# Graph-attention kernel: ordering of the attention-score scratch between groups, with semaphore naming tidied

A Trainium2 kernel in raw Bass, reviewed for correctness before it was run.

## The reference

~~~python
import numpy as np
import jax
import jax.numpy as jnp
def _softmax(x, axis=-1):
    return jax.nn.softmax(x, axis=axis)
def _gelu(x):
    return jax.nn.gelu(x, approximate=True)
def _silu(x):
    return jax.nn.silu(x)
def _sigmoid(x):
    return jax.nn.sigmoid(x)
def _layernorm(x, axis=-1, eps=1e-05):
    m = jnp.mean(x, axis=axis, keepdims=True)
    v = jnp.var(x, axis=axis, keepdims=True)
    return (x - m) / jnp.sqrt(v + eps)
def _scatter_add(tgt, idx, src, axis=0):
    return tgt.at[idx].add(src)
def _segment_sum(src, seg, n):
    return jax.ops.segment_sum(src, seg, n)
kernel_name = 'mk_gnn_preln_d1_gnn_r32_e59da9'
def setup_inputs(seed: int=0):
    np.random.seed(seed)
    _w = jnp.asarray
    def _rec_inputs():
        import jax
        import jax.numpy as jnp
        _gk = jax.random.key(seed)
        x = -0.0003713 + 1 * jax.random.normal(jax.random.fold_in(_gk, 1), (50000, 128), jnp.float32)
        src = jax.random.randint(jax.random.fold_in(_gk, 2), (25000,), 0, 50000, jnp.int32)
        dst = jax.random.randint(jax.random.fold_in(_gk, 3), (25000,), 0, 50000, jnp.int32)
        _o = jnp.argsort(dst, stable=True)
        src = src[_o]
        dst = dst[_o]
        edge_type_64 = jax.random.randint(jax.random.fold_in(_gk, 12), (25000,), 0, 64, jnp.int32)
        return (x, src, dst, edge_type_64)
    x, src, dst, edge_type_64 = _rec_inputs()
    def _L0_gnn_setup():
        import jax, jax.numpy as jnp
        import numpy as np
        N_HOPS = 3
        N_ENTITIES = 3125
        EMB = 128
        N_EDGES = 18750
        N_REL = 64
        key = jax.random.key(seed)
        k1, k2, k3, k4, k5, k6 = jax.random.split(key, 6)
        entity_emb = jax.random.normal(k1, (N_ENTITIES, EMB), dtype=jnp.float32)
        edge_emb = jax.random.normal(k2, (N_REL, EMB), dtype=jnp.float32)
        q_w = jax.random.normal(k3, (EMB, EMB), dtype=jnp.float32) * (1.0 / np.sqrt(EMB))
        k_w = jax.random.normal(k4, (EMB, EMB), dtype=jnp.float32) * (1.0 / np.sqrt(EMB))
        edge_index = jax.random.randint(k5, (2, N_EDGES), 0, N_ENTITIES, dtype=jnp.int64)
        edge_type = jax.random.randint(k6, (N_EDGES,), 0, N_REL, dtype=jnp.int64)
        return {'entity_emb': entity_emb, 'edge_emb': edge_emb, 'q_w': q_w, 'k_w': k_w, 'edge_index': edge_index, 'edge_type': edge_type, 'mess_dropout': 0}
    _L0_gnn_all = _L0_gnn_setup()
    _L0_gnn_in = {k: v for k, v in _L0_gnn_all.items() if k in ('edge_emb', 'q_w', 'k_w')}
    del _L0_gnn_all
    return {'x': x, 'src': src, 'dst': dst, 'edge_type_64': edge_type_64, 'L0_gnn_edge_emb': _L0_gnn_in['edge_emb'], 'L0_gnn_q_w': _L0_gnn_in['q_w'], 'L0_gnn_k_w': _L0_gnn_in['k_w']}
def reference(x, src, dst, edge_type_64, L0_gnn_edge_emb, L0_gnn_q_w, L0_gnn_k_w):
    import jax
    import jax.numpy as jnp
    def _L0_gnn_ref(entity_emb, edge_emb, q_w, k_w, edge_index, edge_type, mess_dropout):
        import jax, jax.numpy as jnp
        import numpy as np
        N_HOPS = 3
        N_ENTITIES = 3125
        EMB = 128
        N_EDGES = 18750
        N_REL = 64
        head = edge_index[0]
        tail = edge_index[1]
        rel = edge_emb[edge_type]
        n = entity_emb.shape[0]
        agg = entity_emb
        out = jnp.zeros_like(entity_emb)
        for _ in range(N_HOPS):
            h = agg[head]
            t = agg[tail]
            left = h @ q_w
            right = jnp.tanh(rel * t @ k_w)
            att = jnp.sum(left * right, axis=1)
            seg_max = jax.ops.segment_max(att, head, num_segments=n)
            e = jnp.exp(att - seg_max[head])
            seg_sum = jax.ops.segment_sum(e, head, num_segments=n)
            w = e / seg_sum[head]
            msg = w[:, None] * rel * t
            summed = jax.ops.segment_sum(msg, head, num_segments=n)
            cnt = jax.ops.segment_sum(jnp.ones_like(att), head, num_segments=n)
            agg = summed / jnp.maximum(cnt, 1.0)[:, None]
            norm = jnp.linalg.norm(agg, axis=1, keepdims=True)
            agg = agg / jnp.maximum(norm, 1e-12)
            out = out + agg + entity_emb
        return out
    edge_index = jnp.stack([src, dst])
    h = jnp.maximum(_layernorm(x, axis=-1), 0.0)
    x = x + _L0_gnn_ref(h, L0_gnn_edge_emb, L0_gnn_q_w, L0_gnn_k_w, edge_index, edge_type_64, 0)
    return x
_drawn_inputs = setup_inputs
def setup_inputs(seed=0):
    import zlib
    import numpy as np
    out = dict(_drawn_inputs(seed))
    spreads = {}
    factors = {}
    for name, (base, spread) in spreads.items():
        noise = np.random.default_rng([zlib.crc32(name.encode()), seed]).standard_normal(out[name].shape)
        drawn = base * np.exp(spread * noise) if base else spread * noise
        out[name] = jnp.asarray(drawn.astype(out[name].dtype))
    for name, factor in factors.items():
        out[name] = (out[name] * factor).astype(out[name].dtype)
    return out
~~~

## The kernel before

This version failed with a data race:

~~~text
RaceCondition: Single-core race (core 0)
WRITE(junk) without proper synchronization with prior op WRITE(junk) which is DVE instruction #2152, but this WRITE is only synchronized with DVE instructions through #2149.
Prior Instruction I-9575 : DVE TensorScalarPtr wait:S[s_zz]>=49 out=[dt.float32@junk_set:[[512, 128], [1, 128]], dt.float32@att_set+192:[[200, 128], [1, 1]]] in=[dt.float32@ps4_set:[[512, 128], [1, 128]], 1, dt.float32@hr_set:[[2048, 128], [1, 128]]] op0=AluOpType.mult reverse0=False op1=AluOpType.mult reverse1=False apply_transpose=False is_tensor_scalar_addr=False is_scalar_tensor_tensor=True is_tensor_tensor_scan=False negate_second_output=False 
Current Instruction I-9580 : DVE TensorScalarPtr wait:S[s_zz]>=50 out=[dt.float32@junk_set:[[512, 128], [1, 128]], dt.float32@att_set+196:[[200, 128], [1, 1]]] in=[dt.float32@ps5_set:[[512, 128], [1, 128]], 1, dt.float32@hr_set+512:[[2048, 128], [1, 128]]] op0=AluOpType.mult reverse0=False op1=AluOpType.mult reverse1=False apply_transpose=False is_tensor_scalar_addr=False is_scalar_tensor_tensor=True is_tensor_tensor_scan=False negate_second_output=False 
~~~

Parts that the change does not touch are left out, as marked.

~~~python
from contextlib import ExitStack
import concourse.bass as bass
from concourse import mybir
F32 = mybir.dt.float32
I32 = mybir.dt.int32
U8 = mybir.dt.uint8
ALU = mybir.AluOpType
ACT = mybir.ActivationFunctionType
N, E, D, NREL = 50000, 25000, 128, 64
HOPS = 3
R = 125
NT = E // R
P = 128
NS = NT * P
Q = NT // 2
GT = 4
NG = NT // GT
NP = NG // 2
TS = 6
RS = 4
SC = 256
LOGN = 15
DC = 8
DROWS = P * DC
ND = -(-N // DROWS)
BIG = 3.0e38
EPS = 1e-5
PADKEY = 65536.0
NOSEG = 200.0
NTYPES_PAD = 64.0
LN_SUM, LN_DIF, LN_Q, LN_D2, LN_V, LN_VE, LN_Y, LN_A, LN_RS, LN_NB = range(10)
RSQRT_BITS = 1597463007.0
NPH = LOGN - 8
ZC = 1000
NZ = N * D // (P * ZC)
def gnn_kernel(nc, x, src, dst, etype, edge_emb, q_w, k_w, out):
    ctx = ExitStack()
    with ctx:
        def sb(name, shape, dt=F32):
            return ctx.enter_context(nc.sbuf_tensor(name, shape, dt))
        def sem(name):
            return ctx.enter_context(nc.semaphore(name))
        def dram(name, shape, dt=F32):
            return nc.dram_tensor(name, shape, dt, kind="Internal").ap()
# ... lines 45 to 50 left out
        acc_d = dram("acc_d", [NG, P, GT * D])
        agg_d = [dram(f"agg{k}_d", [NG, P, GT * D]) for k in range(HOPS - 1)]
        rt = sb("rt", [P, NT, D])
        segbc = sb("segbc", [P, NT, P], U8)
        tr = sb("tr", [P, TS * GT, D])
        xr = sb("xr", [P, TS * GT, D])
        relr = sb("relr", [P, RS * GT, D])
        hr = sb("hr", [P, RS * GT, D])
# ... lines 59 to 78 left out
        lid8 = sb("lid8", [Q, 2, P], U8)
        ty8 = sb("ty8", [Q, 2, P], U8)
        gcol = sb("gcol", [Q, 2, 2])
        rows = sb("rows", [1, 8, NT])
        G_, GN, WGF, WGB, GNEG, GNNEG, WGFN, WGBN = range(8)
        lcol = sb("lcol", [P, NT])
        hidx = sb("hidx", [P, NT], I32)
        tidx = sb("tidx", [P, NT], I32)
        lidx = sb("lidx", [P, NT], I32)
        mfl = sb("mfl", [P, 2, NT])
        invc = sb("invc", [P, NT])
        att = sb("att", [P, NT])
        wcol = sb("wcol", [P, NT])
        wfl = sb("wfl", [P, NT, 2])
        bcg = sb("bcg", [P, 3, NT])
        nrm = sb("nrm", [P, 2, 4, 2 * GT])
        flat = rt[:, :, :].rearrange("p n f -> p (n f)")
        kbuf = [flat[:, i * SC:(i + 1) * SC] for i in range(2)]
        kT = [flat[:, (2 + i) * SC:(3 + i) * SC] for i in range(2)]
        vbuf = flat[:, 4 * SC:5 * SC]
        vT = flat[:, 5 * SC:6 * SC]
        swapm = flat[:, 6 * SC:6 * SC + 128]
        swapd = flat[:, 7 * SC:7 * SC + 128]
        raws = [flat[:, (8 + i) * SC:(9 + i) * SC].bitcast(I32) for i in range(3)]
        sgn = [flat[:, (11 + i) * SC:(12 + i) * SC] for i in range(8)]
        pbits = sb("pbits", [P, 9], I32)
        sgnp = sb("sgnp", [P, 9])
        qw = flat[:, 19 * SC:19 * SC + D]
        def early(k, w, dt=F32):
            v = flat[0:Q, (20 + k) * SC:(20 + k) * SC + 2 * w]
            return (v if dt == F32 else v.bitcast(dt)).rearrange("p (b r) -> p b r", b=2)
        hp = early(0, R + 2)
        vl = early(1, R)
        vi = early(2, R, I32)
        ti = early(3, R, I32)
        LH, LT, LS, LL, LF, LB = range(6)
        lx = [early(4 + k, P) for k in range(6)]
        relf = relr[0:Q, :, :].rearrange("p n f -> p (n f)")
        def lin(k, w):
            return relf[:, k * SC:k * SC + 2 * w].rearrange("p (b r) -> p b r", b=2)
        seg_x, seg_xf, seg_xb, seg_f, seg_b = (lin(k, R) for k in range(5))
        wlin = lin(5, P)
        fxr = relf[:, 6 * SC:8 * SC].rearrange("p (b k f) -> p b k f", b=2, k=2)
        thf = thT[0:1, :, :].rearrange("p n f -> p (n f)")
        whrow = thf[:, 0:NT]
        rscan = [thf[:, (1 + k) * NT:(2 + k) * NT] for k in range(2)]
        rcar = [thf[:, (3 + k) * NT:(4 + k) * NT] for k in range(2)]
        rtTf = rtT[:, :, :].rearrange("p n f -> p (n f)")
        scT = rtTf[:, 0:2 * NT].rearrange("p (k n) -> p k n", k=2)
        cT = rtTf[:, 2 * NT:4 * NT].rearrange("p (k n) -> p k n", k=2)
        zeros = thT[:, :, :].rearrange("p n f -> p (n f)")[:, 0:ZC]
        xd = [hr[:, w * DC:(w + 1) * DC, :] for w in range(2)]
        hd = ohT[:, :, :].rearrange("p u (t f) -> p (u t) f", f=D)
        ps = [ctx.enter_context(nc.psum_tensor(f"ps{i}", [P, GT, D], F32)) for i in range(8)]
        def bank(k):
            return ps[k][:, :, :].rearrange("p n f -> p (n f)")
        s_ld = sem("s_ld")
        s_cl = sem("s_cl")
        s_const = sem("s_const")
        s_zero = sem("s_zero")
        s_z = sem("s_z")
        s_qT = sem("s_qT")
        s_qTs = sem("s_qTs")
        s_dve = sem("s_dve")
        s_srt = sem("s_srt")
        s_xp = sem("s_xp")
        s_go = sem("s_go")
        s_idx = sem("s_idx")
        s_wr = sem("s_wr")
        s_rd = sem("s_rd")
        s_bc = sem("s_bc")
        s_seg = sem("s_seg")
        s_segp = sem("s_segp")
        s_exp = sem("s_exp")
        s_expd = sem("s_expd")
        s_wf = sem("s_wf")
        s_part = sem("s_part")
        s_fix = sem("s_fix")
        s_cy = sem("s_cy")
        s_t = [sem(f"s_t{r}") for r in range(TS)]
        s_ln = sem("s_ln")
        s_lh = sem("s_lh")
        s_ty = [sem(f"s_ty{u}") for u in range(2)]
        s_oh = sem("s_oh")
        s_rel = sem("s_rel")
        s_rele = sem("s_rele")
        s_rs = [sem(f"s_rs{r}") for r in range(RS)]
        s_rl = [sem(f"s_rl{r}") for r in range(RS)]
        s_ac = sem("s_ac")
        s_as = [sem(f"s_as{r}") for r in range(TS)]
        s_cl2 = [sem(f"s_lc{r}") for r in range(TS)]
        s_rt = sem("s_rt")
        s_rtT = sem("s_rtT")
        s_rtTs = sem("s_rtTs")
        s_rg = sem("s_rg")
        s_th = sem("s_th")
        s_zz = sem("s_zz")
        s_att = sem("s_att")
        s_w = sem("s_w")
        s_T = sem("s_T")
        s_sq = sem("s_sq")
        s_nr = sem("s_nr")
        s_ag = sem("s_ag")
        s_cs = sem("s_cs")
        s_fl = [sem(f"s_fl{r}") for r in range(RS)]
        s_sc = [sem(f"s_sc{r}") for r in range(RS)]
        s_xd = [sem(f"s_xd{u}") for u in range(2)]
        s_od = [sem(f"s_od{u}") for u in range(2)]
        s_dln = sem("s_dln")
        s_dh = sem("s_dh")
        s_do = sem("s_do")
        s_pace = sem("s_pace")
        block = ctx.enter_context(nc.Block())
        def tiles(g):
            return slice(g * GT, (g + 1) * GT)
        def ring(buf, g, n):
            return buf[:, (g % n) * GT:(g % n + 1) * GT, :]
        def flat2(ap):
            return ap.rearrange("p n f -> p (n f)")
        def uses(g, n):
            return g // n + 1
        full = [uses(NG - 1 - (NG - 1 - r) % n, n) for n in (1,) for r in (0,)]
        def slot_total(r, n):
            return len(range(r, NG, n))
        def t_value(h, g):
            r = g % TS
            if h == 0:
                return 2 * GT * 16 * uses(g, TS)
            return (2 + h - 1) * GT * 16 * slot_total(r, TS) + GT * 16 * uses(g, TS)
        dense_at = {}
        c = 0
        for ph, every, most in (("S0", 4, 13), ("E1", 4, 12), ("S1", 4, 13), ("E2", 4, 11)):
            for k in range(most):
                dense_at[ph, k * every] = c
                c += 1
        assert c == ND
        def dense_rows(a, c):
            r0 = min(c * DROWS, N - DROWS)
            return a[r0:r0 + DROWS, :].rearrange("(p j) f -> p j f", p=P)
        @block.sync
        def _(sp):
            sp.wait_ge(s_zero, 1)
            for t, a in zip(raws, (src, dst, etype)):
                sp.dma_start(t[0:Q, 0:2 * R], a[0:E].rearrange("(p c) -> p c", c=2 * R)).then_inc(s_ld, 16)
            sp.dma_start(qw, q_w[:, :]).then_inc(s_cl, 16)
            sp.dma_start(kw[:, :], k_w[:, :]).then_inc(s_cl, 16)
            sp.dma_start(emb[:, :], edge_emb[:, :]).then_inc(s_cl, 16)
            sp.wait_ge(s_go, 1)
            sp.dma_start(hs_d[0:1].rearrange("(a b) -> a b", a=1), minus1[:, :]).then_inc(s_wr, 16)
            sp.dma_start(hs_d[1:32769].rearrange("(p c) -> p c", c=SC), kbuf[0]).then_inc(s_wr, 16)
            sp.dma_start(vs_d.rearrange("(p c) -> p c", c=SC), vbuf).then_inc(s_wr, 16)
            sp.wait_ge(s_wr, 48)
            hs_v = bass.AP(tensor=hs_d.tensor, offset=0, ap=[[R, Q], [R * Q, 2], [1, R + 2]])
            sp.dma_start(hp, hs_v).then_inc(s_rd, 16)
            sp.dma_start(vl, vs_d[0:E].rearrange("(b q r) -> q b r", b=2, r=R)).then_inc(s_rd, 16)
            sp.wait_ge(s_go, 2)
            sp.dma_start(typ_d.rearrange("(b q r) -> q b r", b=2, r=P), ty8[:, :, :]).then_inc(s_wr, 16)
            sp.wait_ge(s_go, 3)
            sp.dma_start(lid_d.rearrange("(b q r) -> q b r", b=2, r=P), lid8[:, :, :]).then_inc(s_wr, 16)
            sp.wait_ge(s_wr, 80)
            def load_types(g):
                if g >= 2:
                    sp.wait_ge(s_oh, g - 1)
                sp.dma_start(typ[0:NREL, g % 2, :],
                             typ_d[g * GT * P:(g + 1) * GT * P].rearrange("(a b) -> a b", a=1).broadcast_to([NREL, GT * P])
                             ).then_inc(s_ty[g % 2], 16)
            load_types(0)
            load_types(1)
            sp.dma_start(segbc[:, :, :].rearrange("p n f -> p (n f)"),
                         lid_d[:].rearrange("(a b) -> a b", a=1).broadcast_to([P, NS])).then_inc(s_bc, 16)
            for k in range(NP + 1):
                if k < NP - 1:
                    load_types(2 * k + 2)
                    load_types(2 * k + 3)
                if k > 0:
                    for g in (2 * k - 2, 2 * k - 1):
                        sp.wait_ge(s_ac, g + 1)
                        sp.dma_start(acc_d[g], flat2(ring(xr, g, TS))).then_inc(s_as[g % TS], 16)
                if k < NP:
                    for g in (2 * k, 2 * k + 1):
                        sp.wait_ge(s_rele, g + 1)
                        sp.dma_start(rel_d[g], flat2(ring(relr, g, RS))).then_inc(s_rs[g % RS], 16)
            for r in range(RS):
                sp.wait_ge(s_rs[r], 16 * slot_total(r, RS))
            for r in range(TS):
                sp.wait_ge(s_as[r], 16 * slot_total(r, TS))
            def load_x(c):
                if c >= ND:
                    return
                if c >= 2:
                    sp.wait_ge(s_od[c % 2], 16 * (c // 2))
                sp.dma_start(xd[c % 2], dense_rows(x, c)).then_inc(s_xd[c % 2], 16)
            def store_out(c):
                sp.wait_ge(s_do, c + 1)
                if c == ND - 1:
                    sp.wait_ge(s_od[(c - 1) % 2], 16 * ((c - 1) // 2 + 1))
                sp.dma_start(dense_rows(out, c), xd[c % 2]).then_inc(s_od[c % 2], 16)
            def dense(ph, s):
                if (ph, s - 2) in dense_at:
                    store_out(dense_at[ph, s - 2])
                if (ph, s) in dense_at:
                    load_x(dense_at[ph, s] + 1)
            for h in range(HOPS):
                c0 = h * NG
                if h > 0:
                    sp.wait_ge(s_cs, 16 * NG * h)
                    def load_rel(g):
                        if g < NG:
                            if g >= RS:
                                sp.wait_ge(s_rt, c0 + g - RS + 1)
                            sp.dma_start(flat2(ring(relr, g, RS)), rel_d[g]).then_inc(s_rl[g % RS], 16)
                    def load_agg(g):
                        if g < NG:
                            if g >= TS:
                                sp.wait_ge(s_att, c0 + g - TS + 1)
                            sp.dma_start(flat2(ring(xr, g, TS)), agg_d[h - 1][g]).then_inc(s_cl2[g % TS], 16)
                    for g in range(3):
                        load_rel(g)
                        load_agg(g)
                    load_rel(3)
                    for s in range(NG + 3):
                        if s < NG:
                            load_agg(s + 3)
                            load_rel(s + 4)
                        dense(f"E{h}", s)
                sp.wait_ge(s_fix, h + 1)
                for k in range(2):
                    for b in range(2):
                        sp.dma_start(rt[R + k:R + k + 1, b * Q:(b + 1) * Q, :], fxr[:, b, k, :]).then_inc(s_cy, 16)
                if h < HOPS - 1:
                    if h == 0:
                        load_x(0)
                    for s in range(NG + 2):
                        if s < NG:
                            sp.wait_ge(s_ag, c0 + s + 1)
                            sp.dma_start(agg_d[h][s], flat2(rt[:, tiles(s), :])).then_inc(s_cs, 16)
                        dense(f"S{h}", s)
                else:
                    sp.wait_ge(s_cy, 64 * HOPS)
                    for g in range(NG):
                        if g >= RS:
                            sp.wait_ge(s_ag, c0 + g - RS + 1)
                        sp.dma_start(flat2(ring(xr, g, RS)), acc_d[g]).then_inc(s_fl[g % RS], 16)
                        sp.dma_start(flat2(ring(tr, g, RS)), agg_d[0][g]).then_inc(s_fl[g % RS], 16)
                        sp.dma_start(flat2(ring(relr, g, RS)), agg_d[1][g]).then_inc(s_fl[g % RS], 16)
            for r in range(RS):
                sp.wait_ge(s_sc[r], HOPS * 16 * GT * slot_total(r, RS))
            for u in range(2):
                sp.wait_ge(s_od[u], 16 * len(range(u, ND, 2)))
        @block.gpsimd
        def _(pool):
            G = nc.gpsimd
            def pool_wait(sem_, value):
                pool.wait_ge(sem_, value)
                pool.sem_inc(s_pace, 1)
            G.memset(ident[:, :], 1.0).then_inc(s_const, 1)
            G.iota(pcol[:, :], pattern=[[0, 1]], base=0, channel_multiplier=1,
                   allow_small_or_imprecise_dtypes=True).then_inc(s_const, 1)
            pool.wait_ge(s_const, 2)
            G.affine_select(ident[:, :], ident[:, :], pattern=[[1, P]], base=0, channel_multiplier=-1,
                            compare_op=ALU.is_equal, fill=0.0).then_inc(s_const, 1)
            for k in range(1, 8):
                G.iota(sgn[k], pattern=[[0, SC >> (k + 1)], [-2, 2], [0, 1 << k]], base=1, channel_multiplier=0,
                       allow_small_or_imprecise_dtypes=True).then_inc(s_const, 1)
            G.iota(pbits[:, 8:9], pattern=[[0, 1]], base=0, channel_multiplier=1).then_inc(s_const, 1)
            def fetch(buf, g, t, table, idx, done):
                G.indirect_dma_start(out=buf[:, (g % TS) * GT + t, :], out_offset=None, in_=table[:, :],
                                     in_offset=bass.IndirectOffsetOnAxis(ap=idx[:, g * GT + t:g * GT + t + 1], axis=0)
                                     ).then_inc(done, 16)
            pool_wait(s_idx, 1)
            for g in range(NG):
                if g >= TS:
                    pool_wait(s_rt, g - TS + 1)
                    pool_wait(s_as[g % TS], 16 * (g // TS))
                for t in range(GT):
                    fetch(tr, g, t, x, tidx, s_t[g % TS])
                    fetch(xr, g, t, x, hidx, s_t[g % TS])
            pool_wait(s_z, 16 * NZ)
            for h in range(HOPS):
                c0 = h * NG
                if h > 0:
                    for r in range(RS):
                        pool_wait(s_sc[r], 16 * GT * slot_total(r, RS) * h)
                    for g in range(NG):
                        if g >= TS:
                            pool_wait(s_rt, c0 + g - TS + 1)
                        for t in range(GT):
                            fetch(tr, g, t, ntab_d, tidx, s_t[g % TS])
                if h == HOPS - 1:
                    for u in range(2):
                        pool_wait(s_od[u], 16 * len(range(u, ND, 2)))
                for g in range(NG):
                    pool_wait(s_ag, c0 + g + 1)
                    for t in range(GT):
                        G.indirect_dma_start(out=(out if h == HOPS - 1 else ntab_d)[:, :],
                                             out_offset=bass.IndirectOffsetOnAxis(ap=lidx[:, g * GT + t:g * GT + t + 1], axis=0),
                                             in_=rt[:, g * GT + t, :], in_offset=None, bounds_check=N - 1,
                                             oob_is_err=False).then_inc(s_sc[g % RS], 16)
        @block.vector
        def _(dve):
            V = nc.vector
            class Chain:
                at = 0
                def note(self, ins):
                    self.at = self.at + 1
                    ins.then_inc(s_dve, 1)
# ... lines 385 to 432 left out
            def dense_out(c):
                dve.wait_ge(s_dh, c + 1)
                V.scalar_tensor_tensor(flat2(xd[c % 2]), flat2(hd), 3.0, flat2(xd[c % 2]), ALU.mult, ALU.add).then_inc(s_do, 1)
            def dense(ph, s, between=()):
                if (ph, s - 2) in dense_at:
# ... lines 438 to 526 left out
            ch.note(V.tensor_scalar(seg_x, gf[:, :, :], -1.0, 1.0, ALU.mult, ALU.add))
            ch(V.memset(seg_xf, 1.0))
            ch.note(V.memset(seg_x[:, :, 0:1], 0.0))
            ch(V.memset(seg_xf[:, :, 0:1], 0.0))
            ch(V.tensor_tensor_scan(seg_f.rearrange(fl2), seg_xf.rearrange(fl2), seg_x.rearrange(fl2), 0.0, ALU.mult, ALU.add))
            ch.note(V.tensor_copy(lx[LS][:, :, 0:R], seg_f))
            ch.note(V.memset(lx[LS][:, :, R:R + 1], 0.0))
            ch.note(V.tensor_copy(lx[LS][:, :, R + 1:R + 2], seg_f[:, :, R - 1:R]))
            ch(V.memset(lx[LS][:, :, R + 2:P], NOSEG))
            V.tensor_copy(lid8[:, :, :], lx[LS]).then_inc(s_go, 1)
            ch.note(V.scalar_tensor_tensor(lx[LL][:, :, 0:R], gb[:, :, :], PADKEY, cur, ALU.mult, ALU.add))
            ch.note(V.tensor_tensor(lx[LF][:, :, 0:R], cur, first.to_broadcast([Q, 2, R]), ALU.is_equal))
            ch(V.tensor_tensor(lx[LB][:, :, 0:R], cur, last_.to_broadcast([Q, 2, R]), ALU.is_equal))
            ch.note(V.memset(gf[:, :, 0:1], 0.0))
            ch(V.memset(gb[:, :, R - 1:R], 0.0))
            ch.note(V.tensor_scalar(gfn[:, :, :], gf[:, :, :], BIG, -BIG, ALU.mult, ALU.add))
            ch(V.tensor_scalar(gbn[:, :, :], gb[:, :, :], BIG, -BIG, ALU.mult, ALU.add))
            to_pe()
            row = bank(4)[0:1, :]
            dve.wait_ge(s_z, 16 * NZ)
            ch.note(V.tensor_copy(rows[:, G_, :], row[:, 0:NT]))
            ch(V.tensor_copy(whrow, row[:, NT:2 * NT]))
            ch.note(V.tensor_copy(rows[:, GN, 0:NT - 1], rows[:, G_, 1:NT]))
            ch(V.memset(rows[:, GN, NT - 1:NT], 0.0))
            ch.note(V.tensor_tensor(rows[:, WGF, :], rows[:, G_, :], whrow, ALU.mult))
            ch(V.tensor_tensor(rows[:, WGB, :], rows[:, GN, :], whrow, ALU.mult))
            for a, b in ((G_, GNEG), (GN, GNNEG), (WGF, WGFN), (WGB, WGBN)):
                ch.note(V.tensor_scalar(rows[:, b, :], rows[:, a, :], BIG, -BIG, ALU.mult, ALU.add))
            ch.join()
            to_pe()
            ch.note(V.tensor_copy(lcol[:, :], bank(1)[:, 0:NT]))
            ch.note(V.tensor_copy(lidx[:, :], bank(1)[:, NT:2 * NT]))
            ch.note(V.tensor_copy(mfl[:, :, :].rearrange("p k n -> p (k n)"), bank(2)[:, 0:2 * NT]))
            ch.note(V.tensor_copy(bcg[:, 0:2, :].rearrange("p k n -> p (k n)"), bank(5)[:, 0:2 * NT]))
            ch(V.tensor_copy(bcg[:, 2, :], bank(6)[:, 0:NT]))
            def whole_segments(add, xin):
                op0, op1 = (ALU.mult, ALU.add) if add else (ALU.add, ALU.max)
                GFt, GBt = (gf, gb) if add else (gfn, gbn)
                rg, rgn, rwf, rwb = (G_, GN, WGF, WGB) if add else (GNEG, GNNEG, WGFN, WGBN)
                none = 0.0 if add else -BIG
                fl, bl = (lambda t: t.rearrange(fl2)), (lambda t: t.rearrange(fl2)[:, ::-1])
                ch.note(V.tensor_copy(seg_xf, xin))
                ch.note(V.tensor_copy(seg_xb, xin))
                ch.note(V.tensor_tensor_scan(fl(seg_f), fl(GFt[:, :, :]), fl(xin), none, op0, op1))
                ch(V.tensor_tensor_scan(bl(seg_b), bl(GBt[:, :, :]), bl(xin), none, op0, op1))
                to_pe()
                ch.note(V.tensor_tensor_scan(rscan[0], rows[:, rwf, :], row[:, 0:NT], none, op0, op1))
                ch.note(V.tensor_tensor_scan(rscan[1][:, ::-1], rows[:, rwb, ::-1], row[:, NT:2 * NT][:, ::-1], none, op0, op1))
                ch.note(V.memset(rcar[0][:, 0:1], none))
                ch.note(V.memset(rcar[1][:, NT - 1:NT], none))
                ch.join()
                ch.note(V.tensor_tensor(rcar[0][:, 1:NT], rows[:, rg, 1:NT], rscan[0][:, 0:NT - 1], op0))
                ch(V.tensor_tensor(rcar[1][:, 0:NT - 1], rows[:, rgn, 0:NT - 1], rscan[1][:, 1:NT], op0))
                to_pe()
                car = bank(4)[0:Q, :]
                ch.note(V.tensor_tensor(seg_xf[:, :, 0], xin[:, :, 0], car[:, 400:402], op1))
                ch(V.tensor_tensor(seg_xb[:, :, R - 1], xin[:, :, R - 1], car[:, 402:404], op1))
                ch.note(V.tensor_tensor_scan(fl(seg_f), fl(GFt[:, :, :]), fl(seg_xf), none, op0, op1))
                ch(V.tensor_tensor_scan(bl(seg_b), bl(GBt[:, :, :]), bl(seg_xb), none, op0, op1))
                ch(V.tensor_tensor(seg_f, seg_f, seg_b, op1))
                if add:
                    ch(V.tensor_tensor(seg_f, seg_f, xin, ALU.subtract))
            ch(V.memset(seg_x, 1.0))
            whole_segments(True, seg_x)
            ch(V.tensor_scalar(seg_f, seg_f, 1.0, None, ALU.max))
            ch.note(V.reciprocal(wlin[:, :, 0:R], seg_f))
            ch(V.memset(wlin[:, :, R:P], 1.0))
            to_pe()
            ch(V.tensor_copy(invc[:, :], bank(0)[:, 0:NT]))
            def types_hot(g):
                dve.wait_ge(s_ty[g % 2], 16 * (g // 2 + 1))
                if g >= 2:
                    dve.wait_ge(s_rel, g - 1)
                V.tensor_scalar(ohT[0:NREL, g % 2, :], typ[0:NREL, g % 2, :], pcol[0:NREL, :], None, ALU.is_equal).then_inc(s_oh, 1)
            def product(h, g):
                if h == 0:
                    dve.wait_ge(s_lh, g // 2 + 1)
                    dve.wait_ge(s_rele, g + 1)
                else:
                    dve.wait_ge(s_t[g % TS], t_value(h, g))
                    dve.wait_ge(s_rl[g % RS], 16 * ((h - 1) * slot_total(g % RS, RS) + uses(g, RS)))
                V.tensor_tensor(rt[:, tiles(g), :], ring(tr, g, TS), ring(relr, g, RS), ALU.mult).then_inc(s_rt, 1)
            def base_rows(g):
                V.scalar_tensor_tensor(flat2(ring(xr, g, TS)), flat2(ring(hr, g, RS)), 3.0, flat2(ring(xr, g, TS)),
                                       ALU.mult, ALU.add).then_inc(s_ac, 1)
            def scores(h, g):
                left, n = (hr, RS) if h == 0 else (xr, TS)
                def score(t):
                    if t == 0:
                        dve.wait_ge(s_zz, h * NG + g + 1)
                        if h > 0:
                            dve.wait_ge(s_cl2[g % TS], 16 * ((h - 1) * slot_total(g % TS, TS) + uses(g, TS)))
                    ins = V.scalar_tensor_tensor(junk[:, t, :], ps[4 + g % 2][:, t, :], 1.0, left[:, (g % n) * GT + t, :],
                                                 ALU.mult, ALU.mult, accum_out=att[:, g * GT + t:g * GT + t + 1])
                    if t == GT - 1:
                        ins.then_inc(s_att, 1)
                return [lambda t=t: score(t) for t in range(GT)]
            for h in range(HOPS):
                c0 = h * NG
                if h == 0:
                    for k in range(NP + 1):
                        between = []
                        if k < NP:
                            for g in (2 * k, 2 * k + 1):
                                dve.wait_ge(s_t[g % TS], t_value(0, g))
                                for t in range(GT):
                                    j = (g % TS) * GT + t
                                    ch.note(V.bn_stats(stats[:, (g % 2) * GT + t, :], tr[:, j, :]))
                                    ch.note(V.bn_stats(stats[:, (2 + g % 2) * GT + t, :], xr[:, j, :]))
                            ch.join()
                        if k > 0:
                            between += [lambda g=g: product(0, g) for g in (2 * k - 2, 2 * k - 1)]
                        if k < NP:
                            between += [lambda g=g: types_hot(g) for g in (2 * k, 2 * k + 1)]
                        if k > 0:
                            between += [lambda g=g: base_rows(g) for g in (2 * k - 2, 2 * k - 1)]
                            for g in (2 * k - 2, 2 * k - 1):
                                between += scores(0, g)
                        if k < NP:
                            layer_norm(stats, lns, 4 * GT, s_ln, between)
                        else:
                            for work in between:
                                work()
                else:
                    for s in range(NG + 3):
                        if s < NG:
                            product(h, s)
                        dense(f"E{h}", s, scores(h, s - 3) if s >= 3 else ())
                dve.wait_ge(s_att, c0 + NG)
                to_pe()
                ch(V.tensor_copy(seg_x, ps[4][0:Q, 0:2, 0:R]))
                whole_segments(False, seg_x)
                V.tensor_tensor(seg_x, seg_x, seg_f, ALU.subtract).then_inc(s_exp, 1)
                dve.wait_ge(s_expd, h + 1)
                whole_segments(True, seg_x)
                ch(V.reciprocal(seg_f, seg_f))
                ch.note(V.tensor_tensor(wlin[:, :, 0:R], seg_x, seg_f, ALU.mult))
                ch.note(V.memset(wlin[:, :, R:R + 2], 1.0))
                ch(V.memset(wlin[:, :, R + 2:P], 0.0))
                to_pe()
                ch(V.tensor_copy(wcol[:, :], bank(0)[:, 0:NT]))
                ch.note(V.tensor_tensor(wfl[:, :, 0], wcol[:, :], mfl[:, 0, :], ALU.mult))
                V.tensor_tensor(wfl[:, :, 1], wcol[:, :], mfl[:, 1, :], ALU.mult).then_inc(s_wf, 1)
                dve.wait_ge(s_part, h + 1)
                part = bank(4)[:, 0:2 * NT].rearrange("p (n k) -> p k n", k=2)
                ch.note(V.tensor_tensor_scan(scT[:, 0, :], bcg[:, 0, :], part[:, 1, :], 0.0, ALU.mult, ALU.add))
                ch.note(V.tensor_tensor_scan(scT[:, 1, ::-1], bcg[:, 1, ::-1], part[:, 0, ::-1], 0.0, ALU.mult, ALU.add))
                ch.note(V.memset(cT[:, 0, 0:1], 0.0))
                ch(V.memset(cT[:, 1, NT - 1:NT], 0.0))
                ch.note(V.tensor_tensor(cT[:, 0, 1:NT], bcg[:, 2, 1:NT], scT[:, 0, 0:NT - 1], ALU.mult))
                ch(V.tensor_tensor(cT[:, 1, 0:NT - 1], bcg[:, 2, 1:NT], scT[:, 1, 1:NT], ALU.mult))
                to_pe()
                V.tensor_copy(fxr.rearrange("p b k f -> p (b k) f"), ps[5][0:Q, :, :]).then_inc(s_fix, 1)
                if h == 0:
                    dve.wait_ge(s_bc, 16)
                def weights(g):
                    if g >= 2:
                        dve.wait_ge(s_T, c0 + g - 1)
                    for t in range(GT):
                        n = g * GT + t
                        ins = V.tensor_scalar(rtT[:, (g % 2) * GT + t, :], segbc[:, n, :], lcol[:, n:n + 1], wcol[:, n:n + 1],
                                              ALU.is_equal, ALU.mult)
                    ins.then_inc(s_w, 1)
                def aggregate(k):
                    u = k % 2
                    dve.wait_ge(s_nr, h * NP + k + 1)
                    ch(V.tensor_scalar(nrm[:, u, 1, :], nrm[:, u, 1, :], 1e-12, None, ALU.max))
                    ch(V.reciprocal(nrm[:, u, 2, :], nrm[:, u, 1, :]))
                    ch(V.tensor_tensor(nrm[:, u, 3, :], nrm[:, u, 2, :], invc[:, 2 * k * GT:2 * (k + 1) * GT], ALU.mult))
                    for g in (2 * k, 2 * k + 1):
                        sc = nrm[:, u, 3, (g % 2) * GT:(g % 2 + 1) * GT].unsqueeze(2).to_broadcast([P, GT, D])
                        if h < HOPS - 1:
                            V.tensor_tensor(rt[:, tiles(g), :], ps[g % 4][:, :, :], sc, ALU.mult).then_inc(s_ag, 1)
                        else:
                            ch(V.tensor_tensor(rt[:, tiles(g), :], ps[g % 4][:, :, :], sc, ALU.mult))
                            dve.wait_ge(s_fl[g % RS], 48 * uses(g, RS))
                            ch(V.tensor_tensor(rt[:, tiles(g), :], rt[:, tiles(g), :], ring(xr, g, RS), ALU.add))
                            ch(V.tensor_tensor(rt[:, tiles(g), :], rt[:, tiles(g), :], ring(tr, g, RS), ALU.add))
                            V.tensor_tensor(rt[:, tiles(g), :], rt[:, tiles(g), :], ring(relr, g, RS), ALU.add).then_inc(s_ag, 1)
                for k in range(NP + 1):
                    if k < NP:
                        weights(2 * k)
# ... lines 709 to 715 left out
        def _(act):
            A = nc.scalar
# ... lines 718 to 746 left out
            for h in range(HOPS):
                if h == 0:
                    act.wait_ge(s_z, 16 * NZ)
                    for k in range(NP + 1):
# ... lines 751 to 755 left out
                        if k < NP:
                            act.wait_ge(s_ln, k + 1)
                            if k >= 2:
                                act.wait_ge(s_att, 2 * k - 2)
                            for g in (2 * k, 2 * k + 1):
                                relu_rows(lns, (g % 2) * GT, ring(tr, g, TS), ring(tr, g, TS), GT)
                                ins = relu_rows(lns, (2 + g % 2) * GT, ring(xr, g, TS), ring(hr, g, RS), GT)
                            ins.then_inc(s_lh, 1)
                            for g in (2 * k, 2 * k + 1):
                                act.wait_ge(s_rel, g + 1)
                                if g >= RS:
                                    act.wait_ge(s_rs[g % RS], 16 * (g // RS))
                                    act.wait_ge(s_rt, g - RS + 1)
                                A.copy(ring(relr, g, RS), ps[6 + g % 2][:, :, :]).then_inc(s_rele, 1)
                else:
                    for s in range(NG + 1):
# ... lines 772 to 792 left out
        def _(pe):
            T = nc.tensor
# ... lines 795 to 851 left out
            def keys(h, g):
                pe.wait_ge(s_rtTs, h * NG + g + 1)
                if g >= 2:
                    pe.wait_ge(s_th, h * NG + g - 1)
                T.matmul(bank(2 + g % 2), kw[:, :], flat2(rtT[:, (g % 2) * GT:(g % 2 + 1) * GT, :]), start=True, stop=True).then_inc(s_rg, 1)
            def back(h, g):
                pe.wait_ge(s_th, h * NG + g + 1)
                if g >= 2:
                    pe.wait_ge(s_att, h * NG + g - 1)
                for t in range(GT):
                    ins = T.matmul(ps[4 + g % 2][:, t, :], thT[:, (g % 2) * GT + t, :], qwT[:, :], start=True, stop=True)
# ... lines 863 to 913 left out
_INS = ['x', 'src', 'dst', 'edge_type_64', 'L0_gnn_edge_emb', 'L0_gnn_q_w', 'L0_gnn_k_w']
def kernel(**inputs):
# ... lines 916 to 921 left out
    for name in _INS:
        a = _np.ascontiguousarray(inputs[name])
        arrays[f"in_{name}_dram"] = a
        args.append(nc.dram_tensor(f"in_{name}_dram", a.shape, _mybir.dt.from_np(a.dtype), kind="ExternalInput").ap())
    args.append(nc.dram_tensor("out_0_dram", (50000, 128), _mybir.dt.float32, kind="ExternalOutput").ap())
# ... lines 927 to 930 left out
~~~

## The change

The kernel sorts the edges by head node, runs three attention hops over 50 groups of four edge tiles, and writes x plus the summed hop results. Each group's scores come from four fused multiply-and-accumulate instructions whose elementwise product goes to the scratch `junk`. The change makes the first score of a group wait on `s_att` for the previous group, so that consecutive groups reuse `junk` in order. It also renames the semaphores for the cached aggregate loads to `s_lc` and drops an unused list.

~~~diff
--- before.py
+++ after.py
@@ -165,9 +165,9 @@
         s_rs = [sem(f"s_rs{r}") for r in range(RS)]
         s_rl = [sem(f"s_rl{r}") for r in range(RS)]
         s_ac = sem("s_ac")
         s_as = [sem(f"s_as{r}") for r in range(TS)]
-        s_cl2 = [sem(f"s_lc{r}") for r in range(TS)]
+        s_lc = [sem(f"s_lc{r}") for r in range(TS)]
         s_rt = sem("s_rt")
         s_rtT = sem("s_rtT")
         s_rtTs = sem("s_rtTs")
         s_rg = sem("s_rg")
@@ -196,9 +196,8 @@
         def flat2(ap):
             return ap.rearrange("p n f -> p (n f)")
         def uses(g, n):
             return g // n + 1
-        full = [uses(NG - 1 - (NG - 1 - r) % n, n) for n in (1,) for r in (0,)]
         def slot_total(r, n):
             return len(range(r, NG, n))
         def t_value(h, g):
             r = g % TS
@@ -290,9 +289,9 @@
                     def load_agg(g):
                         if g < NG:
                             if g >= TS:
                                 sp.wait_ge(s_att, c0 + g - TS + 1)
-                            sp.dma_start(flat2(ring(xr, g, TS)), agg_d[h - 1][g]).then_inc(s_cl2[g % TS], 16)
+                            sp.dma_start(flat2(ring(xr, g, TS)), agg_d[h - 1][g]).then_inc(s_lc[g % TS], 16)
                     for g in range(3):
                         load_rel(g)
                         load_agg(g)
                     load_rel(3)
@@ -613,10 +612,12 @@
                 left, n = (hr, RS) if h == 0 else (xr, TS)
                 def score(t):
                     if t == 0:
                         dve.wait_ge(s_zz, h * NG + g + 1)
+                        if h * NG + g > 0:
+                            dve.wait_ge(s_att, h * NG + g)
                         if h > 0:
-                            dve.wait_ge(s_cl2[g % TS], 16 * ((h - 1) * slot_total(g % TS, TS) + uses(g, TS)))
+                            dve.wait_ge(s_lc[g % TS], 16 * ((h - 1) * slot_total(g % TS, TS) + uses(g, TS)))
                     ins = V.scalar_tensor_tensor(junk[:, t, :], ps[4 + g % 2][:, t, :], 1.0, left[:, (g % n) * GT + t, :],
                                                  ALU.mult, ALU.mult, accum_out=att[:, g * GT + t:g * GT + t + 1])
                     if t == GT - 1:
                         ins.then_inc(s_att, 1)
~~~

## The check

The check is the build for the chip, then a run in the instruction-level simulator with its race detector on. The run must end, and the outputs must be finite and agree with the reference within bounds. The ways it can end:

A. it passes
B. a data race: two accesses to the same memory (SBUF, PSUM or DRAM) that nothing orders, a PSUM bank conflict among them
C. a semaphore race: a wait that different increments can meet, or an increment or clear that is not ordered with a wait and can change what the wait sees
D. deadlock or hang: instructions wait on each other for ever, whether the build finds the cycle, the simulator stops, or the run times out
E. NaN or inf turns up in an output or on the way
F. wrong values: finite, but they differ from the reference by more than the check allows
G. a read of memory that was never written or still holds another tile's data, or an access out of bounds
H. the build refuses the kernel: no space, an operand or instruction that the hardware rules do not allow, or a check of the builder such as low-precision accumulation
I. the chip stops the program with an error

## The review, before the run

**The repaired place.** `junk[:, t, :]` is rewritten by every group. The new `dve.wait_ge(s_att, h * NG + g)` waits for the `t == GT - 1` instruction of the previous group. The old report counts VectorE sync as "through #2149", so one wait on the last instruction covers its three predecessors. At g=49, hop 0, it waits for 49, which group 48 supplies. At h=1, g=0 it waits for 50. Only VectorE increments `s_att`, always earlier in its own stream, so this wait cannot deadlock. Within a group the four `junk` slices and `att` columns are disjoint.

**Rename.** `s_cl2` had one producer and one consumer in the shown code, and both are renamed. `full` has no shown use.

**Checked and sound**
- `ps[4 + g % 2]`: `back` waits `s_att` for group g-2, and scores wait `s_zz`.
- `xr` in hops 1 and 2: `load_agg` waits `s_att` at `c0 + g - TS + 1`. Each `s_lc` slot has one load in flight.
- `tr`: one batch per slot, gated by `s_rt`. `t_value` counts 128 per use in hop 0 and 64 later, matching the fetches.
- `rt` rewritten in hop 1: the gathers follow the `s_sc` totals, and the `relr` loads follow `s_cs` at 800.
- SP against VectorE in E1: at step s SP needs product(s) and scores(s-3), both in VectorE's step s. VectorE's inputs were loaded at SP steps s-4 and s-6. There is no cycle.
- Dense chunks: 13+12+13+11 = 49 = ND. The overlapping last store waits for its neighbour, and `pool` waits for all `s_od` before scattering to `out`.
- `s_fl` waits for 48 per use, the full count of three loads.
- Numerics: -BIG-BIG overflows only inside the first scan step, where max discards it.

**Least trusted: the `relr` buffer at the end of hop 0.** The old run stopped at group 49 of hop 0, so nothing later on VectorE has been cleared by the detector.

`relr` has RS=4 slots. In hop 0, SP stores each slot with `sp.dma_start(rel_d[g], flat2(ring(relr, g, RS))).then_inc(s_rs[g % RS], 16)`. The same bytes are also the linear work area: `relf = relr[0:Q, :, :]`, with `seg_x` at columns 0 to 249 of slot 0, and `wlin` and `fxr` further on.

After the scores, VectorE does `dve.wait_ge(s_att, c0 + NG)`, `to_pe()`, then `ch(V.tensor_copy(seg_x, ps[4][0:Q, 0:2, 0:R]))`. That overwrites slot 0, which the store of group 48 reads (48 % 4 = 0). `whole_segments` then overwrites slots holding groups 48, 49 and 46.

The waits on `s_rs` are these:
- ScalarE waits 16*(g//4) before refilling a slot. For g=48 that is 192, covering stores up to group 44. Slot 0 totals 13 stores, or 208.
- SP waits for the totals, but issues nothing more until `s_fix`, which VectorE raises long after `seg_x`.

So the stores of groups 46 to 49 have no shown path to VectorE. `s_att` proves only that `product`, PE and ScalarE are done. The Trainium skill's DMA page makes the completion semaphore the ordering an author has for a transfer. The store has probably finished by then, but the detector judges synchronisation rather than elapsed time: its last report paired two in-order VectorE instructions.

A wait on `s_rs` in the left-out PE code, ScalarE code or helper bodies could close this. Elsewhere the author puts such a wait directly before the write, as with `dve.wait_ge(s_z, 16 * NZ)` ahead of `whrow`, and no counterpart stands here. The remedy is to wait on VectorE for `16 * slot_total(r, RS)` on every `s_rs[r]` before `seg_x` in hop 0.

Chances: A 0.25, B 0.60, C 0.03, D 0.03, E 0.01, F 0.04, G 0.01, H 0.02, I 0.01.
Forecast: B

## The result

The version failed with a data race.

~~~text
RaceCondition: Single-core race (core 0)
WRITE(relr) without proper synchronization with prior op READ(relr) that updates s_rs0 to 208, but this WRITE only waited on s_rs0 >= 192. The prior op is SDMA packets on HWDGE queue of SP (qSPDynamicHW) engines 0,1,2,3,4,5,6,7,8,9,10,11,12,13,14,15 (#160 on engine 0).
Prior Instruction I-363 :  SP DMACopy wait:S[s_rele]>=49 out=[dt.float32@rel_d_set+3145728:[[512, 128], [1, 512]]] in=[dt.float32@relr_set:[[2048, 128], [1, 512]]] queue=qSPDynamicHW mode=Copy oob_is_err=True cce_op=AluOpType.bypass single_packet=False ant_dge_precooked=True  update:S[s_rs0]+=16
Current Instruction I-9636 : DVE TensorCopy wait:S[s_segp]>=7 out=[dt.float32@relr_set:[[2048, 100], [1, 250]]] in=[dt.float32@ps4_set:[[512, 100], [128, 2], [1, 125]]]  update:S[s_dve]++1
Prior Instruction Traceback:
  File
~~~

## The repair

A later version passed the same check. Against the failing version:

~~~diff
--- before.py
+++ after.py
@@ -648,18 +648,21 @@
                         else:
                             for work in between:
                                 work()
                 else:
                     for s in range(NG + 3):
                         if s < NG:
                             product(h, s)
                         dense(f"E{h}", s, scores(h, s - 3) if s >= 3 else ())
                 dve.wait_ge(s_att, c0 + NG)
+                if h == 0:
+                    for r in range(RS):
+                        dve.wait_ge(s_rs[r], 16 * slot_total(r, RS))
                 to_pe()
                 ch(V.tensor_copy(seg_x, ps[4][0:Q, 0:2, 0:R]))
                 whole_segments(False, seg_x)
                 V.tensor_tensor(seg_x, seg_x, seg_f, ALU.subtract).then_inc(s_exp, 1)
                 dve.wait_ge(s_expd, h + 1)
                 whole_segments(True, seg_x)
                 ch(V.reciprocal(seg_f, seg_f))
                 ch.note(V.tensor_tensor(wlin[:, :, 0:R], seg_x, seg_f, ALU.mult))
                 ch.note(V.memset(wlin[:, :, R:R + 2], 1.0))
~~~

## Why

**The fault.** `relr` has two uses, and nothing orders the last stores of the first before VectorE's writes of the second. In hop 0 it is a ring of RS = 4 slots. ScalarE fills a slot, VectorE reads it in `product`, and SP stores it with `sp.dma_start(rel_d[g], flat2(ring(relr, g, RS))).then_inc(s_rs[g % RS], 16)`. Through `relf = relr[0:Q, :, :]` the same bytes are also the linear work area. After the last scores VectorE runs:

`dve.wait_ge(s_att, c0 + NG)`
`to_pe()`
`ch(V.tensor_copy(seg_x, ps[4][0:Q, 0:2, 0:R]))`

**Reading the message.**
- The prior DMA writes `rel_d_set+3145728`. A group is 128 * 512 = 65536 elements, and 3145728 / 65536 = 48. Its wait `s_rele>=49` is g + 1 for g = 48. Since 48 % 4 = 0, it reads slot 0.
- Slot 0 is stored for g = 0, 4, ..., 48, which is 13 stores, so its completion brings `s_rs0` to 13 * 16 = 208.
- The current write covers 100 partitions by 250 elements from the start of `relr`. Its source is `ps4` as 2 x 125. That is the copy into `seg_x`.
- VectorE is credited with only 192. This fits ScalarE's `act.wait_ge(s_rs[g % RS], 16 * (g // RS))` at g = 48, which is 16 * 12. That wait clears the store of group 44 so that slot 0 can be refilled. It reaches VectorE through `s_rele` and the wait in `product`.

**The order of events.** ScalarE's copy of group 48 raises `s_rele` to 49, which releases both SP's store and VectorE's `product`. VectorE goes on through the scores and `to_pe()` to the copy. None of these steps waits for the store. SP does wait for every `s_rs` total, but only on its own queue. Its next issue follows `sp.wait_ge(s_fix, h + 1)`, and VectorE raises `s_fix` after `seg_x` has been written.

**Relation to the change.** The diff touches none of these lines. The earlier run stopped on the `junk` race in the scores of group 49, which VectorE runs before this copy. The new `s_att` wait let the run go further and reach a race that was already in the text.

**The repair.** These three lines remove the fault:

`if h == 0:`
`for r in range(RS):`
`dve.wait_ge(s_rs[r], 16 * slot_total(r, RS))`

For slot 0 the wait is 208, exactly the missing value. The four waits are 208, 208, 192 and 192, and they cover the last stores, groups 48, 49, 46 and 47. Those slots are overwritten by `seg_x` and `seg_xf` (slot 0), `seg_xb` and `seg_f` (slot 1), `seg_b` and `wlin` (slot 2) and `fxr` (slot 3).

This is a real ordering, because VectorE now holds the overwrite until the reads have completed. Limiting it to h = 0 fits the code: later hops load `relr` from `rel_d`, and no shown line stores its slots to `rel_d` again. The `fxr` copies into `rt` do read slot 3 in every hop, but they count on `s_cy`, not `s_rs`.

The waits do not deadlock. `product` has already waited for `s_rele` of every group, and `base_rows` has already raised `s_ac` for every group, so SP can issue all its stores. The repair shows no other changed line, and the version passed.

**Not settled.** The report names one pair of accesses. Whether the stores of groups 46, 47 and 49 would have been reported in turn, and whether a wait for slot 0 alone would pass, was not run.

## On a chip

It could do harm: if the store of group 48 were late, `rel_d[48]` could take score values in place of part of its relation rows, and hops 1 and 2 would load them with no error raised. The Trainium skill's page "DMA: Bandwidth & Descriptors" says that only the full completion count means a transfer has finished, and the code gave VectorE no such wait. How often it would strike is not shown; the scores and `to_pe()` lie between `product` and the copy, so the store may usually be done by then.

## The review in hindsight

The review chose the right letter and named the very pair in the message: the store of group 48 from slot 0, and the copy into `seg_x`. The deciding step was to set the last wait against the total: "For g=48 that is 192, covering stores up to group 44. Slot 0 totals 13 stores, or 208." Both numbers stand in the tool text.

Two further steps carried it there. It saw that the earlier run had ended at group 49 of hop 0, so later VectorE code had not been cleared by that run. It also did not count SP's own waits on the totals as protection, since SP issues nothing that VectorE waits for before `seg_x`.

It left open that a wait on `s_rs` in the omitted bodies could close the gap. The message shows that none did: no path to the copy carried more than 192. Its proposed remedy is the one the later version used.

## What to carry to other kernels

When a ring buffer is later used as scratch under another name, list every reader of its last trip, DMA stores included, and find a wait on the engine that overwrites it. The wait that guards refilling a slot covers the store before the last, so compare its highest value with the semaphore's total. A wait on the queue that issued the stores does not by itself protect another engine; look for something raised after that wait which the other engine waits on before it overwrites. After one race is cured, review the code past the point where the earlier run stopped.
